# A change to a kernel

A Trainium2 kernel in raw Bass. Each change is traced through the code before it is run; then its result is given, and at the end why.

## The inputs

From the reference program:

~~~python
kernel_name = 'mk_adaln_d1_jaxref_r8_123a10'
~~~

The reference program's inputs, by name, type and shape:

~~~text
L0_attn_x: float32 [2, 1024, 128]
L0_attn_wq: float32 [128, 128]
L0_attn_w_down: float32 [128, 64]
L0_attn_wk_up: float32 [64, 128]
L0_attn_wv_up: float32 [64, 128]
L0_attn_wo: float32 [128, 128]
L0_ffn_Wg: float32 [4, 128, 4]
L0_ffn_bg: float32 [4, 4]
L0_ffn_W1: float32 [4, 128, 512]
L0_ffn_b1: float32 [4, 512]
L0_ffn_W2: float32 [4, 512, 128]
L0_ffn_b2: float32 [4, 128]
L0_c: float32 [2, 128]
L0_wmod: float32 [128, 768]
~~~

## The kernel

This version passes the check below. Parts that the changes do not touch are left out, as marked.

~~~python
import concourse.bass as bass
import numpy as np
from concourse import mybir
from contextlib import ExitStack
F32 = mybir.dt.float32
F32R = mybir.dt.float32r
BF16 = mybir.dt.bfloat16
ALU = mybir.AluOpType
ACT = mybir.ActivationFunctionType
AX = mybir.AxisListType
P = 128
B, T, E = 2, 1024, 128
NH, D = 16, 8
LAT = 64
NE, R, FF = 4, 4, 512
PAGE = 32
TOK = B * T
NT = TOK // P
CH = 512
NCH = TOK // CH
TPC = CH // P
JB = T // P
HG = 4
NG = NH // HG
GROUPS = B * NG
SLOTS = 3
SCALE = float(D) ** -0.5
EPS = 1e-5
Q_PIECE = [0, 0, 1]
K_PIECE = [0, 1, 0]
TERMS = len(Q_PIECE)
HROWS = 32
ROW_MAX = TERMS * D
ROW_PAGE = ROW_MAX + 2
ROW_END = ROW_PAGE + 4
NPAGE = T // PAGE
PPB = P // PAGE
MASKED = -3.0e38
UNITS = [
# ... lines 40 to 50 left out
NU = len(UNITS)
FIRST_UNIT = [0, 3]
LAST_UNIT = [2, NU - 1]
BINS = [
# ... lines 55 to 65 left out
PAIRS = HG // 2
NBINS = len(BINS) * PAIRS
LEAD = 4
TURN_AFTER = 2 * PAIRS
PAIR_HEADS = [2, 0]
BUSY_FIRST, BUSY_LATER = 2, 2
def cut(rows, own_rows, blocks):
    pieces = []
    for at, off, first, width, own, own_first in blocks:
        for r, x, w in ((own_rows, 0 if own_first else width - own, own), (rows, own if own_first else 0, width - own)):
            if w:
                pieces.append((r, at, off + x, first + x, w))
    return pieces
SCORE_PIECES = [cut(ROW_PAGE, ROW_END, [(j, off, q0, nq, P if j // TPC == c else 0, True) for j, off, q0, nq in blocks])
                for c, blocks in UNITS]
BIN_PIECES = [cut(ROW_MAX, ROW_END, [(t, x * keys, k0, keys, P if k0 + keys == (t + 1) * P else 0, False)
                                     for x, (t, k0) in enumerate(blocks)])
              for blocks, keys, _, _ in BINS]
MOST_PIECES = max(len(p) for p in SCORE_PIECES + BIN_PIECES)
class Mem:
    def __init__(self, nc, stack):
        self.nc, self.stack = nc, stack
    def sb(self, name, shape, dt=F32):
        return self.stack.enter_context(self.nc.sbuf_tensor(name, shape, dt))
    def ps(self, name, shape, dt=F32):
        return self.stack.enter_context(self.nc.psum_tensor(name, shape, dt))
    def sem(self, name):
        return self.stack.enter_context(self.nc.semaphore(name))
def adaln_block(nc, w, out):
    with ExitStack() as stack:
        m = Mem(nc, stack)
        m.w, m.out = w, out
        m.qp = nc.dram_tensor("q_rows", (GROUPS, HG, HROWS, T), F32).ap()
        m.kp = nc.dram_tensor("k_rows", (GROUPS, HG, HROWS, T), F32).ap()
        m.x = m.sb("x_sb", [P, NT, E])
        m.ident = m.sb("ident", [P, P])
        m.modc = m.sb("modc", [P, 6, B])
        m.gbd = m.sb("gb_diag", [P, B, P])
        m.wog = m.sb("wog", [P, B, E])
        m.w1_hi = m.sb("w1_hi", [P, NE, FF], F32R)
        m.w1_lo = m.sb("w1_lo", [P, NE, FF], F32R)
        m.w2_hi = m.sb("w2_hi", [P, NE * FF // P, E], F32R)
        m.w2_lo = m.sb("w2_lo", [P, NE * FF // P, E], F32R)
        m.cur = m.sb("cur", [P, NCH, CH])
        m.mv = m.sb("mv", [P, NT, 2])
        m.stats = m.sb("stats", [P, NT, 6])
        m.ve = m.sb("ve", [P, NT, 1])
        m.sd = m.sb("sd", [P, NT, 1])
        m.rstd = m.sb("rstd", [P, NT, 1])
        m.nw = m.sb("nw", [P, NT, 1])
        m.wg = m.sb("wg_sb", [P, R + 1, NE])
        m.bg = m.sb("bg_sb", [P, R + 1, 1, NE])
        m.b1 = m.sb("b1_sb", [P, NE, FF // P])
        m.b2 = m.sb("b2_sb", [P, NE])
        m.tri = m.sb("tri", [P, 2, NE, NE])
        with ExitStack() as upto_attention:
            ma = Mem(nc, upto_attention)
            m.v = ma.sb("v_all", [P, GROUPS, JB, HG * D])
            m.ks = [ma.sb(f"ks{s}", [P, T], F32R) for s in range(SLOTS)]
            m.qs = [ma.sb(f"qs{s}", [P, T], F32R) for s in range(SLOTS)]
            m.qk_in = [ma.sem(f"qk_in{s}") for s in range(SLOTS)]
            m.pieces = [ma.sb(f"pieces_{s}", [P, NCH, 2, CH], F32R) for s in "qk"]
            m.pieces_out = ma.sem("pieces_out")
            with ExitStack() as part:
                prep(nc, m, Mem(nc, part))
            m.ovs = ma.sb("ovs", [P, GROUPS, 2, CH])
            with ExitStack() as part:
                attention(nc, m, Mem(nc, part))
        with ExitStack() as part:
            ffn(nc, m, Mem(nc, part))
def rstd_steps(nc, v, link, var_ok, sqrt_ok, m, tiles=slice(0, NT), turn=0):
    ve, rstd, nw = m.ve[:, tiles, :], m.rstd[:, tiles, :], m.nw[:, tiles, :]
    nc.vector.tensor_scalar(ve, m.mv[:, tiles, 1:2], EPS, None, ALU.add).then_inc(var_ok, 1)
    v.wait_ge(sqrt_ok, turn + 1)
    link(nc.vector.reciprocal(rstd, m.sd[:, tiles, :]))
    link(nc.vector.tensor_tensor(nw, rstd, rstd, ALU.mult))
    link(nc.vector.tensor_tensor(nw, nw, ve, ALU.mult))
    link(nc.vector.tensor_scalar(nw, nw, -0.5, 1.5, ALU.mult, ALU.add))
    link(nc.vector.tensor_tensor(rstd, rstd, nw, ALU.mult))
def load_group(sp, m, g, s):
    for dst, src in ((m.ks[s], m.kp), (m.qs[s], m.qp)):
        sp.dma_start(dst[:, :].bitcast(F32), src[g].rearrange("h r t -> (h r) t")).then_inc(m.qk_in[s], 16)
def prep(nc, m, l):
    w = m.w
    ct, ce, sc = (l.sb(n, [P, B]) for n in ("ct", "ce", "sc"))
    wmod = l.sb("wmod", [P, 6 * E])
    wq, wqs = l.sb("wq", [E, E]), l.sb("wqs", [E, E])
    wd = l.sb("wd", [E, LAT])
    wk, wks = l.sb("wk", [LAT, E]), l.sb("wks", [LAT, E])
    wv = l.sb("wv", [LAT, E])
    wo = l.sb("wo", [E, E])
    cos, sin = l.sb("cos", [P, T]), l.sb("sin", [P, T])
    xn = l.sb("xn", [P, NT, E])
    lat = l.sb("lat", [LAT, 2, CH])
    ga = l.sb("ga", [P, B, E])
    gt, gs = l.sb("gt", [P, B, E]), l.sb("gs", [P, B, E])
    bt, bs = l.sb("bt", [P, B]), l.sb("bs", [P, B])
    rc = [l.sb(f"rc{s}", [P, CH]) for s in "qk"]
    rs = [l.sb(f"rs{s}", [P, CH]) for s in "qk"]
    ro = [l.sb(f"ro{s}", [P, 2, CH]) for s in "qk"]
    pieces = m.pieces
    turned = [l.ps(f"turned{i}", [P, CH]) for i in range(2)]
    pq = [l.ps(f"pq{i}", [P, CH]) for i in range(2)]
    pk = [l.ps(f"pk{i}", [P, CH]) for i in range(2)]
    plat = l.ps("plat", [P, CH])
    pmod = l.ps("pmod", [P, CH])
    in_c, in_mod, in_w, in_tab, in_rows = (l.sem(n) for n in ("in_c", "in_mod", "in_w", "in_tab", "in_rows"))
    in_x = [l.sem(f"in_x{c}") for c in range(NCH)]
    exp_c, silu_c, mods, mod_read = (l.sem(n) for n in ("exp_c", "silu_c", "mods", "mod_read"))
    var_ok, sqrt_ok, xn_ok, turn_ok, h_ok = (l.sem(n) for n in ("var_ok", "sqrt_ok", "xn_ok", "turn_ok", "h_ok"))
    swap_ok, q_ok, lat_ok, lat_sb, k_ok, v_ok, v_sb = (
        l.sem(n) for n in ("swap_ok", "q_ok", "lat_ok", "lat_sb", "k_ok", "v_ok", "v_sb"))
    rot, rot_read = l.sem("rot"), l.sem("rot_read")
    piece0, piece1 = l.sem("piece0"), l.sem("piece1")
    dve, pieces_out = l.sem("dve_prep"), m.pieces_out
    with nc.Block() as block:
        @block.sync
        def _(sp):
            x_dram = w["x"].rearrange("b (t p) e -> p (b t) e", p=P)
            for c in range(NCH):
                sp.dma_start(m.x[:, TPC * c:TPC * (c + 1), :], x_dram[:, TPC * c:TPC * (c + 1), :]).then_inc(in_x[c], 16)
            for rows, dst in ((w["k_rows"], m.kp), (w["q_rows"], m.qp)):
                sp.dma_start(dst.rearrange("g h r t -> (g h) r t")[:, ROW_MAX:HROWS, :],
                             rows.rearrange("(a r) t -> a r t", a=1).broadcast_to([GROUPS * HG, HROWS - ROW_MAX, T]))\
                    .then_inc(in_rows, 16)
            for c in range(NCH):
                b, at = c // 2, slice(CH * (c % 2), CH * (c % 2) + CH)
                for side, (dst, which) in enumerate(((m.qp, Q_PIECE), (m.kp, K_PIECE))):
                    n = 2 * c + side + 1
                    rows = dst[b * NG:(b + 1) * NG].rearrange("g h r t -> (g h) r t")
                    sp.wait_ge(piece0, n)
                    sp.wait_ge(piece1, n)
                    for term, x in enumerate(which):
                        sp.dma_start(rows[:, D * term:D * (term + 1), at],
                                     pieces[side][:, c, x, :].bitcast(F32)).then_inc(pieces_out, 16)
                if c == 1:
                    sp.wait_ge(in_rows, 32)
                    sp.wait_ge(pieces_out, 16 * 4 * TERMS)
                    load_group(sp, m, 0, 0)
                    load_group(sp, m, 1, 1)
        @block.scalar
        def _(act):
            act.dma_start(ct[:, :], w["c"]).then_inc(in_c, 16)
            act.dma_start(wmod[:, :], w["wmod"]).then_inc(in_mod, 16)
            act.dma_start(m.ident[:, :], w["ident"]).then_inc(in_mod, 16)
            for dst, name in ((wq, "wq"), (wd, "w_down"), (wk, "wk_up"), (wv, "wv_up"), (wo, "wo")):
                act.dma_start(dst[:, :], w[name]).then_inc(in_w, 16)
            act.dma_start(cos[:, :], w["cos"]).then_inc(in_tab, 16)
            act.dma_start(sin[:, :], w["sin"]).then_inc(in_tab, 16)
            act.wait_ge(in_c, 16)
            nc.scalar.activation(ce[:, :], ct[:, :], ACT.Exp, scale=-1.0).then_inc(exp_c, 1)
            act.wait_ge(var_ok, 1)
            nc.scalar.activation(m.sd[:, :, :], m.ve[:, :, :], ACT.Sqrt).then_inc(sqrt_ok, 1)
            def hidden(c):
                b = c // 2
                act.wait_ge(turn_ok, c + 1)
                nc.scalar.activation(m.cur[:, c, :], turned[c % 2][:, :], ACT.Identity,
                                     bias=m.modc[:, 0, b:b + 1], scale=m.modc[:, 1, b:b + 1]).then_inc(h_ok, 1)
            def first_piece(c, side):
                act.wait_ge(rot, 2 * c + side + 1)
                nc.scalar.activation(pieces[side][:, c, 0, :], ro[side][:, c % 2, :], ACT.Copy).then_inc(piece0, 1)
            act.wait_ge(mod_read, 1)
            hidden(0)
            for c in range(NCH + 1):
                if c < NCH:
                    act.wait_ge(lat_ok, c + 1)
                    nc.scalar.activation(lat[:, c % 2, :], plat[0:LAT, :], ACT.Copy).then_inc(lat_sb, 1)
                if c + 1 < NCH:
                    hidden(c + 1)
                if c >= 1:
                    first_piece(c - 1, 0)
                    first_piece(c - 1, 1)
                if c < NCH:
                    b, j = c // 2, TPC * (c % 2)
                    act.wait_ge(v_ok, c + 1)
                    nc.scalar.activation(m.v[:, b * NG:(b + 1) * NG, j:j + TPC, :],
                                         pmod[:, :].rearrange("p (j g r) -> p g j r", j=TPC, g=NG),
                                         ACT.Copy).then_inc(v_sb, 1)
        @block.gpsimd
        def _(pool):
            for c in range(NCH):
                for side in range(2):
                    pool.wait_ge(piece0, 2 * c + side + 1)
                    nc.gpsimd.tensor_tensor(pieces[side][:, c, 1, :], ro[side][:, c % 2, :], pieces[side][:, c, 0, :],
                                            ALU.subtract).then_inc(piece1, 1)
        @block.vector
        def _(v):
            links = [0]
            def link(ins):
                links[0] += 1
                ins.then_inc(dve, 1)
                v.wait_ge(dve, links[0])
            for c in range(NCH):
                v.wait_ge(in_x[c], 16)
                for t in range(TPC * c, TPC * c + TPC):
                    s = nc.vector.bn_stats(m.stats[:, t, :], m.x[:, t, :])
                if c == 1:
                    v.wait_ge(exp_c, 1)
                    link(nc.vector.tensor_scalar(ce[:, :], ce[:, :], 1.0, None, ALU.add))
                    link(nc.vector.reciprocal(ce[:, :], ce[:, :]))
                    nc.vector.tensor_tensor(sc[:, :], ct[:, :], ce[:, :], ALU.mult).then_inc(silu_c, 1)
            link(s)
            for t in range(NT):
                s = nc.vector.bn_aggr(m.mv[:, t, :], m.stats[:, t, :])
            link(s)
            rstd_steps(nc, v, link, var_ok, sqrt_ok, m)
            v.wait_ge(mods, 1)
            link(nc.vector.tensor_copy(m.modc[:, :, :], pmod[:, 0:6 * B].rearrange("p (i b) -> p i b", b=B)))
            for i in (1, 4):
                s = nc.vector.tensor_scalar(m.modc[:, i, :], m.modc[:, i, :], 1.0, None, ALU.add)
            s.then_inc(mod_read, 1)
            for c in range(NCH):
                for t in range(TPC * c, TPC * c + TPC):
                    s = nc.vector.tensor_scalar(xn[:, t, :], m.x[:, t, :], m.mv[:, t, 0:1], m.rstd[:, t, :],
                                                ALU.subtract, ALU.mult)
                s.then_inc(xn_ok, 1)
                if c == 0:
                    v.wait_ge(in_w, 80)
                    for dst, src in ((wqs, wq), (wks, wk)):
                        pd, ps = (a[:, :].rearrange("p (i two) -> p i two", two=2) for a in (dst, src))
                        nc.vector.tensor_scalar(pd[:, :, 0:1], ps[:, :, 1:2], -1.0, None, ALU.mult)
                        s = nc.vector.tensor_copy(pd[:, :, 1:2], ps[:, :, 0:1])
                    s.then_inc(swap_ok, 1)
                    nc.vector.tensor_copy(ga[:, :, :], pmod[:, E:E + B * E].rearrange("p (b e) -> p b e", b=B))\
                        .then_inc(mod_read, 1)
            v.wait_ge(in_tab, 32)
            for c in range(NCH):
                tab = slice(CH * (c % 2), CH * (c % 2) + CH)
                for side, (ready, pp) in enumerate(((q_ok, pq), (k_ok, pk))):
                    n = 2 * c + side
                    v.wait_ge(ready, c + 1)
# ... lines 297 to 304 left out
            for g, t, s in ((ga[:, :, :], gt[:, :, :], gs[:, :, :]), (m.modc[:, 5, :], bt[:, :], bs[:, :])):
                link(nc.vector.tensor_scalar(t, g, -1.0, None, ALU.mult))
                link(nc.vector.tensor_tensor(t, t, g, ALU.max))
                link(nc.vector.tensor_scalar(t, t, 0.25, None, ALU.max))
                link(nc.vector.tensor_scalar(s, g, 0.0, 2.0, ALU.is_ge, ALU.mult))
                link(nc.vector.tensor_scalar(s, s, -1.0, None, ALU.add))
                link(nc.vector.tensor_tensor(t, t, s, ALU.mult))
            for b in range(B):
                nc.vector.tensor_tensor(m.wog[:, b, :], wo[:, :], gt[:, b, :], ALU.mult)
                nc.vector.tensor_scalar(m.gbd[:, b, :], m.ident[:, :], bt[:, b:b + 1], None, ALU.mult)
        @block.tensor
        def _(pe):
            pe.wait_ge(silu_c, 1)
            pe.wait_ge(in_mod, 32)
            for i in range(6):
                nc.tensor.matmul(pmod[:, i * B:(i + 1) * B], wmod[:, i * E:(i + 1) * E], sc[:, :], start=True, stop=True)
            for b in range(B):
                mm = nc.tensor.matmul(pmod[:, E + b * E:E + (b + 1) * E], sc[:, b:b + 1].broadcast_to([P, P]),
                                      wmod[:, 2 * E:3 * E], start=True, stop=True)
            mm.then_inc(mods, 1)
            def turn(c):
                pe.wait_ge(xn_ok, c + 1)
                if c >= 2:
                    pe.wait_ge(h_ok, c - 1)
                for i in range(TPC):
                    mm = nc.tensor.transpose(turned[c % 2][:, i * P:(i + 1) * P], xn[:, TPC * c + i, :], m.ident[:, :])
                mm.then_inc(turn_ok, 1)
            turn(0)
            pe.wait_ge(swap_ok, 1)
            for c in range(NCH):
                pe.wait_ge(h_ok, c + 1)
                if c >= 1:
                    pe.wait_ge(lat_sb, c)
                nc.tensor.matmul(plat[0:LAT, :], wd[:, :], m.cur[:, c, :], start=True, stop=True).then_inc(lat_ok, 1)
                if c + 1 < NCH:
                    turn(c + 1)
                if c >= 1:
                    pe.wait_ge(rot_read, 2 * c)
                nc.tensor.matmul(pq[0][:, :], wq[:, :], m.cur[:, c, :], start=True, stop=True)
                nc.tensor.matmul(pq[1][:, :], wqs[:, :], m.cur[:, c, :], start=True, stop=True).then_inc(q_ok, 1)
                pe.wait_ge(lat_sb, c + 1)
                nc.tensor.matmul(pk[0][:, :], wk[:, :], lat[:, c % 2, :], start=True, stop=True)
                nc.tensor.matmul(pk[1][:, :], wks[:, :], lat[:, c % 2, :], start=True, stop=True).then_inc(k_ok, 1)
                if c == 0:
                    pe.wait_ge(mod_read, 2)
                if c >= 1:
                    pe.wait_ge(v_sb, c)
                for i in range(TPC):
                    mm = nc.tensor.matmul(pmod[:, i * P:(i + 1) * P], lat[:, c % 2, i * P:(i + 1) * P], wv[:, :],
                                          start=True, stop=True)
                mm.then_inc(v_ok, 1)
def attention(nc, m, l):
    ST_RING, PROBS, MX_RING = 3, 3, 2
    probs = [l.sb(f"probs{s}", [P, HG, CH]) for s in range(PROBS)]
    vs = [l.sb(f"vs{s}", [P, JB, HG, 32]) for s in range(SLOTS)]
    mcol = [l.sb(f"mcol{s}", [P, HG, 12]) for s in range(2)]
    mpc = l.sb("mpc", [P, HG, 2, JB])
    mrow = l.sb("mrow", [HG * 2 * JB, P])
    w1_raw = l.sb("w1_raw", [P, NE, FF])
    w2_raw = l.sb("w2_raw", [P, NE * FF // P, E])
    rec = l.sb("rec", [P, 2, NH, 1])
    att = l.sb("att", [P, 2, NH, D])
    att_t = l.sb("att_t", [P, 2, P])
    xn = w1_raw[:, :, :].rearrange("p e (t x) -> p (e t) x", x=E)
    st = l.ps("st", [P, ST_RING, CH])
    ov = l.ps("ov", [P, CH])
    mx = l.ps("mx", [P, MX_RING, PAIRS, CH])
    mrow_in = [l.sem(f"mrow_in{s}") for s in range(SLOTS)]
    st_done, exp_done, pv_done, ov_read = (l.sem(n) for n in ("st_done", "exp_done", "pv_done", "ov_read"))
    bin_full, bin_read, mchain = (l.sem(n) for n in ("bin_full", "bin_read", "mchain"))
    vs_init, vs_ok, w_in, w_hi, w_lo, small_in = (
        l.sem(n) for n in ("vs_init", "vs_ok", "w_in", "w_hi", "w_lo", "small_in"))
    heads_ok, rec_ok, att_ok, back_ok, att_sb, add_ok, x_ok = (
        l.sem(n) for n in ("heads_ok", "rec_ok", "att_ok", "back_ok", "att_sb", "add_ok", "x_ok"))
    dve, var_ok, sqrt_ok, xn_ok, ht_ok, h_ok = (
        l.sem(n) for n in ("dve_proj", "var2_ok", "sqrt2_ok", "xn2_ok", "ht_ok", "h2_ok"))
    CHAIN = 3
    STEPS = GROUPS * NU
    MAXIMA = NBINS * GROUPS + GROUPS
    FIRST_TILE = STEPS - NU - LEAD + 2
    heads, turned, added = [mx[:, i, 0, :] for i in range(2)], mx[:, 0, 1, 0:P], mx[:, 1, 1, 0:E]
    def batch_tiles(b):
        return slice(JB * b, JB * (b + 1))
    def uses(g):
        return g // SLOTS + 1
    def bin_at(g, n):
        return n if g == 0 else NBINS + (NBINS + 1) * (g - 1) + n + (n >= TURN_AFTER)
    def turn_at(g):
        return NBINS + (NBINS + 1) * g + (TURN_AFTER if g + 1 < GROUPS else 0)
    def turn_due(m_unit):
        g, u = divmod(m_unit, NU)
        return g - 1 if 1 <= g <= GROUPS and u == TURN_AFTER // PAIRS - 1 else None
    with nc.Block() as block:
        @block.sync
        def _(sp):
            def max_rows(g):
                s = g % SLOTS
                sp.wait_ge(bin_read, turn_at(g) + 1)
                for h in range(HG):
                    n = 2 * JB
                    sp.dma_start(m.qs[s][HROWS * h + ROW_MAX:HROWS * h + ROW_MAX + 2, :].bitcast(F32),
                                 mrow[n * h:n * (h + 1), :]).then_inc(mrow_in[s], 16)
            sp.dma_start(w1_raw[:, :, :], m.w["W1"].rearrange("e h f -> h e f")).then_inc(w_in, 16)
            sp.dma_start(w2_raw[:, :, :], m.w["W2"].rearrange("e (c f) h -> f (e c) h", f=P)).then_inc(w_in, 16)
            sp.dma_start(m.wg[:, 0:R, :], m.w["Wg"]).then_inc(small_in, 16)
            sp.dma_start(m.wg[:, R:R + 1, :], m.w["Wg"][:, R - 1:R, :]).then_inc(small_in, 16)
            sp.dma_start(m.bg[:, 0:R, :, :], m.w["bg"]).then_inc(small_in, 16)
            sp.dma_start(m.bg[:, R:R + 1, :, :], m.w["bg"][:, R - 1:R, :, :]).then_inc(small_in, 16)
            sp.dma_start(m.b1[:, :, :], m.w["b1"]).then_inc(small_in, 16)
            sp.dma_start(m.b2[:, :], m.w["b2"]).then_inc(small_in, 16)
            sp.dma_start(m.tri[:, :, :, :], m.w["tri"]).then_inc(small_in, 16)
            load_group(sp, m, 2, 2)
            sp.wait_ge(m.pieces_out, 16 * NCH * 2 * TERMS)
            for g in range(GROUPS):
                max_rows(g)
                if g >= 1 and g + 2 < GROUPS:
                    sp.wait_ge(st_done, HG * NU * g)
                    load_group(sp, m, g + 2, (g + 2) % SLOTS)
            sp.wait_ge(small_in, 112)
        @block.gpsimd
        def _(pool):
            def stage(g):
                s = g % SLOTS
                nc.gpsimd.tensor_copy(vs[s][:, :, :, 0:D],
                                      m.v[:, g, :, :].rearrange("p j (h d) -> p j h d", d=D)).then_inc(vs_ok, 1)
            def take_apart(g):
                mc = mcol[g % 2]
                nm = mc[:, :, 0:JB]
                hi, lo = mpc[:, :, 0, :], mpc[:, :, 1, :]
                pool.wait_ge(mchain, CHAIN * g + 1)
                if g >= 1:
                    pool.wait_ge(bin_full, turn_at(g - 1) + 1)
                nc.gpsimd.tensor_copy(hi.bitcast(F32R), nm).then_inc(mchain, 1)
                pool.wait_ge(mchain, CHAIN * g + 2)
                nc.gpsimd.tensor_tensor(lo.bitcast(F32R), nm, hi, ALU.subtract).then_inc(mchain, 1)
            for s in range(SLOTS):
                nc.gpsimd.memset(vs[s][:, :, :, :], 0.0).then_inc(vs_init, 1)
            pool.wait_ge(vs_init, SLOTS)
            for s in range(SLOTS):
                nc.gpsimd.memset(vs[s][:, :, :, D:D + 1], 1.0).then_inc(vs_init, 1)
            pool.wait_ge(vs_init, 2 * SLOTS)
            stage(0)
            stage(1)
            stage(2)
            take_apart(0)
            pool.wait_ge(w_in, 32)
            for e in range(NE):
                c = slice(e * FF // P, (e + 1) * FF // P)
                nc.gpsimd.tensor_copy(m.w1_hi[:, e, :], w1_raw[:, e, :])
                nc.gpsimd.tensor_copy(m.w2_hi[:, c, :], w2_raw[:, c, :]).then_inc(w_hi, 1)
                pool.wait_ge(w_hi, e + 1)
                nc.gpsimd.tensor_tensor(m.w1_lo[:, e, :], w1_raw[:, e, :], m.w1_hi[:, e, :], ALU.subtract)
                nc.gpsimd.tensor_tensor(m.w2_lo[:, c, :], w2_raw[:, c, :], m.w2_hi[:, c, :],
                                        ALU.subtract).then_inc(w_lo, 1)
            for g in range(1, GROUPS):
                take_apart(g)
                if g + 2 < GROUPS:
                    pool.wait_ge(pv_done, NU * g)
                    stage(g + 2)
        @block.scalar
        def _(act):
            def exps(k, h):
                u = k % NU
                n = sum(b[3] for b in UNITS[u][1])
                act.wait_ge(st_done, HG * k + h + 1)
                if h == 0 and k >= PROBS:
                    act.wait_ge(pv_done, k + 1 - PROBS)
                nc.scalar.activation(probs[k % PROBS][:, h, 0:n], st[:, (HG * k + h) % ST_RING, 0:n], ACT.Exp,
                                     scale=SCALE).then_inc(exp_done, 1)
            def keep_output(k):
                g, u = divmod(k, NU)
                c = UNITS[u][0]
                act.wait_ge(pv_done, k + 1)
                nc.scalar.activation(m.ovs[:, g, c, :], ov[:, :], ACT.Copy).then_inc(ov_read, 1)
            for k in range(STEPS):
                for h in range(HG):
                    exps(k, h)
                if k >= 1 and (k - 1) % NU in LAST_UNIT:
                    keep_output(k - 1)
            keep_output(STEPS - 1)
            for b in range(B):
                act.wait_ge(var_ok, b + 1)
                nc.scalar.activation(m.sd[:, batch_tiles(b), :], m.ve[:, batch_tiles(b), :], ACT.Sqrt).then_inc(sqrt_ok, 1)
            for c in range(NCH):
                b = c // 2
                act.wait_ge(ht_ok, c + 1)
                nc.scalar.activation(m.cur[:, c, :], st[:, c % ST_RING, :], ACT.Identity,
                                     bias=m.modc[:, 3, b:b + 1], scale=m.modc[:, 4, b:b + 1]).then_inc(h_ok, 1)
        @block.vector
        def _(v):
            def read_bin(g, n):
                b, pair = divmod(n, PAIRS)
                blocks, keys, slot, step = BINS[b]
                at = bin_at(g, n)
                v.wait_ge(bin_full, at + 1)
                if n == 0 and g >= 2:
                    v.wait_ge(mchain, CHAIN * (g - 1))
                nc.vector.tensor_reduce(mcol[g % 2][:, PAIR_HEADS[pair]:PAIR_HEADS[pair] + 2, slot:slot + step * (len(blocks) - 1) + 1:step],
                                        mx[:, at % MX_RING, :, 0:len(blocks) * keys].rearrange("p h (b k) -> p h b k", k=keys),
                                        AX.X, ALU.max, negate=True).then_inc(bin_read, 1)
            def keep_rows(g):
                at = turn_at(g)
                v.wait_ge(bin_full, at + 1)
                if g >= 1:
                    v.wait_ge(mrow_in[(g - 1) % SLOTS], 16 * HG * uses(g - 1))
                nc.vector.tensor_copy(mrow[:, :], mx[0:HG * 2 * JB, at % MX_RING, 0, 0:P]).then_inc(bin_read, 1)
            def merge(g):
                mc = mcol[g % 2]
                v.wait_ge(bin_read, bin_at(g, NBINS - 1) + 1)
                nc.vector.tensor_tensor(mc[:, :, 4:8], mc[:, :, 4:8], mc[:, :, 8:12], ALU.min).then_inc(mchain, 1)
# ... lines 515 to 524 left out
            def link(ins):
                links[0] += 1
                ins.then_inc(dve, 1)
                v.wait_ge(dve, links[0])
            def divide(t):
                v.wait_ge(heads_ok, t + 1)
                if t >= 2:
                    v.wait_ge(back_ok, t - 1)
                o = heads[t % 2].rearrange("p (h r) -> p h r", r=32)
                nc.vector.reciprocal(rec[:, t % 2, :, :], o[:, :, D:D + 1]).then_inc(rec_ok, 1)
                v.wait_ge(rec_ok, t + 1)
                nc.vector.tensor_tensor(att[:, t % 2, :, :], o[:, :, 0:D],
                                        rec[:, t % 2, :, :].broadcast_to([P, NH, D]), ALU.mult).then_inc(att_ok, 1)
            def keep_turned(t):
                v.wait_ge(back_ok, t + 1)
                if t >= 2:
                    v.wait_ge(add_ok, t - 1)
                nc.vector.tensor_copy(att_t[:, t % 2, :], turned).then_inc(att_sb, 1)
            def residual(t):
                v.wait_ge(add_ok, t + 1)
                nc.vector.tensor_tensor(m.x[:, t, :], m.x[:, t, :], added, ALU.add).then_inc(x_ok, 1)
                v.wait_ge(x_ok, t + 1)
                return nc.vector.bn_stats(m.stats[:, t, :], m.x[:, t, :])
            def moments(t):
                return nc.vector.bn_aggr(m.mv[:, t, :], m.stats[:, t, :])
            def norm(b):
                for t in range(JB * b, JB * (b + 1)):
                    last = moments(t)
                link(last)
                rstd_steps(nc, v, link, var_ok, sqrt_ok, m, batch_tiles(b), b)
                v.wait_ge(w_lo, NE)
                for c in range(2 * b, 2 * b + 2):
                    for t in range(TPC * c, TPC * c + TPC):
                        last = nc.vector.tensor_scalar(xn[:, t, :], m.x[:, t, :], m.mv[:, t, 0:1], m.rstd[:, t, :],
                                                       ALU.subtract, ALU.mult)
                    last.then_inc(xn_ok, 1)
            for step in range(NT + 2):
                if step < NT:
                    divide(step)
                if 1 <= step <= NT:
                    keep_turned(step - 1)
                if 2 <= step:
                    last = residual(step - 2)
                if step == JB + 4:
                    link(last)
                    norm(0)
            link(last)
            norm(1)
        @block.tensor
        def _(pe):
            def score_room(k, h):
                g, u = divmod(k, NU)
                n = HG * k + h
                if u == 0:
                    pe.wait_ge(m.qk_in[g % SLOTS], 32 * uses(g))
                    pe.wait_ge(mrow_in[g % SLOTS], 16 * HG * uses(g))
                if n >= ST_RING:
                    pe.wait_ge(exp_done, n + 1 - ST_RING)
            def score(k, h, x):
                g, u = divmod(k, NU)
                s, n, r0, c = g % SLOTS, HG * k + h, HROWS * h, UNITS[u][0]
                rows, j, off, q, w = SCORE_PIECES[u][x]
                mm = nc.tensor.matmul(st[:, n % ST_RING, off:off + w], m.ks[s][r0:r0 + rows, j * P:(j + 1) * P],
                                      m.qs[s][r0:r0 + rows, c * CH + q:c * CH + q + w], start=True, stop=True)
                if x == len(SCORE_PIECES[u]) - 1:
                    mm.then_inc(st_done, 1)
            def bin_room(g, n):
                at = bin_at(g, n)
                if n == 0:
                    pe.wait_ge(m.qk_in[g % SLOTS], 32 * uses(g))
                if at >= MX_RING:
                    pe.wait_ge(bin_read, at + 1 - MX_RING)
            def bin_piece(g, n, x):
                s, at = g % SLOTS, bin_at(g, n)
                b, pair = divmod(n, PAIRS)
                rows, t, off, k0, w = BIN_PIECES[b][x]
                for i in range(2):
                    r0 = HROWS * (PAIR_HEADS[pair] + i)
                    mm = nc.tensor.matmul(mx[:, at % MX_RING, i, off:off + w], m.qs[s][r0:r0 + rows, t * P:(t + 1) * P],
                                          m.ks[s][r0:r0 + rows, k0:k0 + w], start=True, stop=True)
                if x == len(BIN_PIECES[b]) - 1:
                    mm.then_inc(bin_full, 1)
            def fill_bin(g, n):
                bin_room(g, n)
                for x in range(len(BIN_PIECES[n // PAIRS])):
                    bin_piece(g, n, x)
            def keep_busy(k, slot):
                keys = m.ks[k // NU % SLOTS]
                for i in range(BUSY_FIRST if k < NU else BUSY_LATER):
                    nc.tensor.matmul(mx[:, slot, i, :], keys[:, 0:P], keys[:, 0:CH], start=True, stop=True)
            def quad(k, pair):
                g, u = divmod(k + NU + LEAD, NU)
                n = PAIRS * u + pair
                if g < GROUPS:
                    bin_room(g, n)
                    if pair == 1:
                        keep_busy(k, bin_at(g, n) % MX_RING)
                score_room(k, 2 * pair + 1)
                for x in range(MOST_PIECES):
                    for h in (2 * pair, 2 * pair + 1):
                        if x < len(SCORE_PIECES[k % NU]):
                            score(k, h, x)
                    if g < GROUPS and x < len(BIN_PIECES[n // PAIRS]):
                        bin_piece(g, n, x)
            def weigh(k):
                g, u = divmod(k, NU)
                s = g % SLOTS
                c, blocks = UNITS[u]
                pe.wait_ge(exp_done, HG * (k + 1))
                if u == 0:
                    pe.wait_ge(vs_ok, g + 1)
                if u in FIRST_UNIT and 2 * g + c > 0:
                    pe.wait_ge(ov_read, 2 * g + c)
                for j, off, q0, nq in blocks:
                    for h in range(HG):
                        mm = nc.tensor.matmul(ov[32 * h:32 * h + 32, q0:q0 + nq],
                                              vs[s][:, j, h, :], probs[k % PROBS][:, h, off:off + nq],
                                              start=u in FIRST_UNIT, stop=u in LAST_UNIT,
                                              skip_group_check=True)
                mm.then_inc(pv_done, 1)
            def turn_maxima(g):
                at = turn_at(g)
                pe.wait_ge(mchain, CHAIN * (g + 1))
                pe.wait_ge(bin_read, at + 1 - MX_RING)
                nc.tensor.transpose(mx[0:HG * 2 * JB, at % MX_RING, 0, 0:P],
                                    mpc[:, :, :, :].rearrange("p h c t -> p (h c t)"),
                                    m.ident[:, :]).then_inc(bin_full, 1)
# ... lines 652 to 662 left out
            def back(t):
                pe.wait_ge(att_ok, t + 1)
                if t >= 1:
                    pe.wait_ge(att_sb, t)
                nc.tensor.transpose(turned, att[:, t % 2, :, :].rearrange("p h d -> p (h d)"),
                                    m.ident[:, :]).then_inc(back_ok, 1)
            def wo(t):
                pe.wait_ge(att_sb, t + 1)
                if t >= 1:
                    pe.wait_ge(x_ok, t)
                nc.tensor.matmul(added, att_t[:, t % 2, :], m.wog[:, t // JB, :], start=True, stop=True).then_inc(add_ok, 1)
            def project(step):
                if 0 <= step < NT:
                    to_tokens(step)
                if 1 <= step <= NT:
                    back(step - 1)
                if 2 <= step:
                    wo(step - 2)
            def normed(c):
                pe.wait_ge(xn_ok, c + 1)
                if c >= ST_RING:
                    pe.wait_ge(h_ok, c - ST_RING + 1)
                for i in range(TPC):
                    mm = nc.tensor.transpose(st[:, c % ST_RING, i * P:(i + 1) * P], xn[:, TPC * c + i, :], m.ident[:, :])
                mm.then_inc(ht_ok, 1)
            for unit in range(NU + LEAD):
                for pair in range(PAIRS):
                    fill_bin(unit // NU, PAIRS * (unit % NU) + pair)
                if turn_due(unit) is not None:
                    turn_maxima(turn_due(unit))
            for k in range(STEPS):
                for pair in range(PAIRS):
                    quad(k, pair)
                if turn_due(k + NU + LEAD) is not None:
                    turn_maxima(turn_due(k + NU + LEAD))
                if k >= 1:
                    weigh(k - 1)
                project(k - FIRST_TILE)
            weigh(STEPS - 1)
            pe.wait_ge(exp_done, HG * STEPS)
            for step in range(STEPS - FIRST_TILE, NT + 2):
                project(step)
                if step == JB + 5:
                    normed(0)
                    normed(1)
            normed(2)
            normed(3)
def ffn(nc, m, l):
    Q = FF // P
    K = NE * Q
    CHUNKS = R * NCH
    N = CHUNKS * K
    AHEAD, RING = 3, 4
    m.gates = nc.dram_tensor("gate_rows", (2, NE * TPC, P), F32).ap()
    cur_hi = l.sb("cur_hi", [P, NCH, CH], F32R)
    cur_lo = l.sb("cur_lo", [P, NCH, CH], F32R)
    gel = [l.sb(f"gel{i}", [P, CH]) for i in range(RING)]
    gel_hi = [l.sb(f"gel_hi{i}", [P, CH], F32R) for i in range(RING)]
    gel_lo = [l.sb(f"gel_lo{i}", [P, CH], F32R) for i in range(RING)]
    cwb = [l.sb(f"cwb{i}", [P, NE, CH]) for i in range(2)]
    part = l.sb("part", [P, 2, CH])
    log = l.sb("log", [P, TPC, NE])
    ge, gt = l.sb("at_least", [P, TPC, NE, NE]), l.sb("above", [P, TPC, NE, NE])
# ... lines 726 to 733 left out
    cur_ok, hi_ok, hid_ok, gel_ok, lo_ok, y_ok = (
        l.sem(n) for n in ("cur_ok", "hi_ok", "hid_ok", "gel_ok", "lo_ok", "y_ok"))
    log_ok, gap_ok, th_ok, cw_ok, turn_ok, cwt_ok, part_ok, add_ok, chain = (
        l.sem(n) for n in ("log_ok", "gap_ok", "th_ok", "cw_ok", "pcw_ok", "cwt_ok", "part_ok", "addf_ok", "chain"))
    gate_out = l.sem("gate_out")
    gate_in = [l.sem(f"gate_in{i}") for i in range(2)]
    last_ok, out_ok, stored = (l.sem(n) for n in ("last_ok", "out_ok", "stored"))
    LINKS = 10
    def split_step(n):
        return n // K, n % K // Q, n % Q
    LOGITS, RANKS, TANH, WEIGHTS, TURN, KEEP = [-26], [-25, -23, -22, -21], [-20], [-19], [-18], [-17]
    LAST = [28]
    EARLY = min(LOGITS)
    def due(steps, n, first=0):
        return [(k, x) for k in range(first, CHUNKS) for x, at in enumerate(steps) if K * k + at == n]
    def last_bank(c):
        return pcw if c % 2 else plog
    with nc.Block() as block:
        @block.tensor
        def _(pe):
            def up(n):
# ... lines 755 to 758 left out
                if n >= RING:
                    pe.wait_ge(gel_ok, n - RING + 1)
                f = slice(q * P, (q + 1) * P)
                h = hid[n % RING][:, :]
                nc.tensor.matmul(h, m.w1_hi[:, e, f], cur_hi[:, c, :], start=True, stop=False)
                nc.tensor.matmul(h, m.w1_hi[:, e, f], cur_lo[:, c, :], start=False, stop=False)
                nc.tensor.matmul(h, m.w1_lo[:, e, f], cur_hi[:, c, :], start=False, stop=True).then_inc(hid_ok, 1)
            def down(n):
                k, e, q = split_step(n)
                if q == 0 and NE * k + e >= 2:
                    pe.wait_ge(part_ok, NE * k + e - 1)
                pe.wait_ge(lo_ok, n + 1)
                o, x, first, last = y[e % 2][:, :], e * Q + q, q == 0, q == Q - 1
                nc.tensor.matmul(o, m.w2_hi[:, x, :], gel_hi[n % RING][:, :], start=first, stop=False)
                nc.tensor.matmul(o, m.w2_lo[:, x, :], gel_hi[n % RING][:, :], start=False, stop=False)
                nc.tensor.matmul(o, m.w2_hi[:, x, :], gel_lo[n % RING][:, :], start=False, stop=last).then_inc(y_ok, 1)
            def logits(k):
                r, c = divmod(k, NCH)
                if r >= 1:
                    pe.wait_ge(add_ok, NE * (k - NCH + 1))
                if k >= 1:
                    pe.wait_ge(chain, LINKS * (k - 1) + 1)
                for i in range(TPC):
                    mm = nc.tensor.matmul(plog[:, i * NE:(i + 1) * NE], m.cur[:, c, i * P:(i + 1) * P],
                                          m.wg[:, r, :], start=True, stop=True)
                mm.then_inc(log_ok, 1)
            def turn(k):
                pe.wait_ge(cw_ok, k + 1)
                if k >= 1:
                    pe.wait_ge(cwt_ok, k)
                nc.tensor.transpose(pcw[0:NE * TPC, 0:P], cw[:, :, :].rearrange("p e t -> p (e t)"),
                                    m.ident[:, :]).then_inc(turn_ok, 1)
            def last(c):
                pe.wait_ge(add_ok, NE * (CHUNKS - NCH + c + 1))
# ... lines 793 to 802 left out
            def events(n):
                for k, _ in due(LOGITS, n):
                    logits(k)
                for k, _ in due(TURN, n):
                    turn(k)
                for k, _ in due(LAST, n, CHUNKS - NCH):
                    last(k - (CHUNKS - NCH))
# ... lines 810 to 820 left out
        @block.scalar
        def _(act):
            def gelu(n):
                k, e, q = split_step(n)
                act.wait_ge(hid_ok, n + 1)
                if n >= RING:
                    act.wait_ge(y_ok, n - RING + 1)
                bias = m.b1[:, e, q:q + 1]
                nc.scalar.activation(gel[n % RING][:, :], hid[n % RING][:, :], ACT.Gelu_apprx_tanh, bias=bias)
                nc.scalar.activation(gel_hi[n % RING][:, :], hid[n % RING][:, :], ACT.Gelu_apprx_tanh,
                                     bias=bias).then_inc(gel_ok, 1)
            def tanh(k):
                act.wait_ge(gap_ok, k + 1)
                nc.scalar.activation(th[:, :, :], gap[:, :, :], ACT.Tanh).then_inc(th_ok, 1)
            def keep(k):
                act.wait_ge(turn_ok, k + 1)
                if k >= 1:
                    act.wait_ge(gate_out, 16 * k)
                nc.scalar.activation(cwt[:, :], pcw[0:NE * TPC, 0:P], ACT.Copy).then_inc(cwt_ok, 1)
            def events(n):
                for k, _ in due(TANH, n):
                    tanh(k)
                for k, _ in due(KEEP, n):
                    keep(k)
            nc.scalar.activation(cur_hi[:, 0, :], m.cur[:, 0, :], ACT.Copy).then_inc(hi_ok, 1)
            gelu(0)
            for n in range(EARLY, 0):
                events(n)
            for n in range(N):
                if n + 1 < N:
                    gelu(n + 1)
                events(n)
        @block.vector
        def _(v):
            def low(n):
                v.wait_ge(gel_ok, n + 1)
                nc.vector.tensor_tensor(gel_lo[n % RING][:, :], gel[n % RING][:, :], gel_hi[n % RING][:, :],
                                        ALU.subtract).then_inc(lo_ok, 1)
            def linker(k, at):
                at = [at]
                def link(ins):
                    at[0] += 1
                    ins.then_inc(chain, 1)
                    v.wait_ge(chain, LINKS * k + at[0])
                return link
            def ranks(k, stage):
                link = linker(k, [0, 3, 5, 7][stage])
                if stage == 0:
                    v.wait_ge(log_ok, k + 1)
                    link(nc.vector.tensor_tensor(log[:, :, :], plog[:, 0:TPC * NE].rearrange("p (t e) -> p t e", e=NE),
                                                 m.bg[:, k // NCH, :, :].broadcast_to([P, TPC, NE]), ALU.add))
# ... lines 872 to 880 left out
                if stage == 2:
                    link(nc.vector.tensor_reduce(rank[:, :, :], ge[:, :, :, :], AX.X, ALU.add))
                    nc.vector.tensor_scalar(half[:, :, :], rank[:, :, :], 1.5, 0.5, ALU.is_lt, ALU.mult)
                    link(nc.vector.tensor_scalar(hdiff[:, :, :], rank[:, :, :], 0.5, None, ALU.is_lt))
                if stage == 3:
                    link(nc.vector.tensor_tensor(hdiff[:, :, :], hdiff[:, :, :], half[:, :, :], ALU.subtract))
                    link(nc.vector.tensor_tensor(dl[:, :, :], hdiff[:, :, :], log[:, :, :], ALU.mult))
                    nc.vector.tensor_reduce(gap[:, :, :], dl[:, :, :], AX.X, ALU.add).then_inc(gap_ok, 1)
            def weights(k):
                link = linker(k, LINKS - 1)
                v.wait_ge(th_ok, k + 1)
                if k >= 1:
                    v.wait_ge(turn_ok, k)
                by_token = cw[:, :, :].rearrange("p e t -> p t e")
                link(nc.vector.tensor_tensor(by_token, hdiff[:, :, :], th[:, :, :].broadcast_to([P, TPC, NE]),
                                             ALU.mult))
                nc.vector.tensor_tensor(by_token, by_token, half[:, :, :], ALU.add).then_inc(cw_ok, 1)
            def combine(k, e):
                n = NE * k + e
                v.wait_ge(y_ok, Q * (n + 1))
                if e == 0:
                    v.wait_ge(gate_in[k % 2], 16 * (k // 2 + 1))
                if n >= 2:
                    v.wait_ge(add_ok, n - 1)
                nc.vector.scalar_tensor_tensor(out=part[:, e % 2, :], in0=y[e % 2][:, :], scalar=m.b2[:, e:e + 1],
                                               in1=cwb[k % 2][:, e, :], op0=ALU.add, op1=ALU.mult).then_inc(part_ok, 1)
            def result(c):
                v.wait_ge(last_ok, c + 1)
                xs = m.x[:, TPC * c:TPC * (c + 1), :]
                nc.vector.tensor_tensor(xs, xs, last_bank(c)[:, :].rearrange("p (t e) -> p t e", e=E),
                                        ALU.add).then_inc(out_ok, 1)
            def events(n):
                for k, stage in due(RANKS, n):
                    ranks(k, stage)
                for k, _ in due(WEIGHTS, n):
                    weights(k)
                for k, _ in due(LAST, n - 1, CHUNKS - NCH):
                    result(k - (CHUNKS - NCH))
# ... lines 919 to 931 left out
            result(NCH - 1)
        @block.gpsimd
        def _(pool):
            def parts(k):
                c = k % NCH
                nc.gpsimd.tensor_copy(cur_hi[:, c, :], m.cur[:, c, :]).then_inc(hi_ok, 1)
                pool.wait_ge(hi_ok, k + 1)
                nc.gpsimd.tensor_tensor(cur_lo[:, c, :], m.cur[:, c, :], cur_hi[:, c, :],
                                        ALU.subtract).then_inc(cur_ok, 1)
            pool.wait_ge(cur_ok, 1)
            for c in range(1, NCH):
                parts(c)
            for k in range(CHUNKS):
                c = k % NCH
                for e in range(NE):
                    n = NE * k + e
                    pool.wait_ge(part_ok, n + 1)
                    if n >= 1:
                        pool.wait_ge(add_ok, n)
                    nc.gpsimd.tensor_tensor(m.cur[:, c, :], m.cur[:, c, :], part[:, e % 2, :],
                                            ALU.add).then_inc(add_ok, 1)
                if k + NCH < CHUNKS:
                    pool.wait_ge(add_ok, n + 1)
                    parts(k + NCH)
        @block.sync
        def _(sp):
            def spread(k):
                s = k % 2
                sp.wait_ge(cwt_ok, k + 1)
                if k >= 2:
                    sp.wait_ge(gate_in[s], 16 * (k // 2))
                sp.dma_start(m.gates[s], cwt[:, :]).then_inc(gate_out, 16)
                sp.wait_ge(gate_out, 16 * (k + 1))
                if k >= 2:
                    sp.wait_ge(part_ok, NE * (k - 1))
                sp.dma_start(cwb[s][:, :, :].rearrange("p e n -> p (e n)"),
                             m.gates[s].rearrange("(a r) p -> a (r p)", a=1).broadcast_to([P, NE * CH]))\
                    .then_inc(gate_in[s], 16)
            for k in range(CHUNKS):
                spread(k)
            for c in range(NCH):
                sp.wait_ge(out_ok, c + 1)
                sp.dma_start(m.out.rearrange("b (t p) e -> p (b t) e", p=P)[:, TPC * c:TPC * (c + 1), :],
                             m.x[:, TPC * c:TPC * (c + 1), :]).then_inc(stored, 16)
            sp.wait_ge(stored, 16 * NCH)
def constants():
    inv = 1.0 / 10000.0 ** (np.arange(0, D, 2, dtype=np.float32) / D)
    ang = np.outer(np.arange(T, dtype=np.float32), inv)
    pair = np.arange(P) % D // 2
    page = np.arange(T) // PAGE % PPB
    own = np.arange(PPB)[:, None]
    k_rows = np.zeros((HROWS - ROW_MAX, T), np.float32)
    k_rows[0:2] = 1.0
    k_rows[2:2 + PPB] = page[None, :] == own
    q_rows = np.zeros((HROWS - ROW_MAX, T), np.float32)
    q_rows[2:2 + PPB] = np.where(page[None, :] < own, MASKED, 0.0)
    j, e = np.arange(NE)[None, :], np.arange(NE)[:, None]
    return {
        "cos": np.ascontiguousarray(np.cos(ang).T[pair]),
        "sin": np.ascontiguousarray(np.sin(ang).T[pair]),
        "ident": np.eye(P, dtype=np.float32),
        "k_rows": k_rows,
# ... lines 994 to 996 left out
_INS = {
# ... lines 998 to 1001 left out
def kernel(**inputs):
# ... lines 1003 to 1008 left out
    given["Wg"] = np.ascontiguousarray(given["Wg"].transpose(1, 0, 2))
    given["bg"] = np.ascontiguousarray(np.broadcast_to(given["bg"][None, :, None, :], (P, R, 1, NE)))
    given["b1"] = np.ascontiguousarray(given["b1"].reshape(NE, FF // P, P).transpose(2, 0, 1))
    given["b2"] = np.ascontiguousarray(given["b2"].T)
    for name, a in {**given, **constants()}.items():
        arrays[f"in_{name}"] = a
        dram[name] = nc.dram_tensor(f"in_{name}", a.shape, mybir.dt.from_np(a.dtype), kind="ExternalInput").ap()
    out = nc.dram_tensor("out", (B, T, E), F32, kind="ExternalOutput").ap()
# ... lines 1017 to 1019 left out
~~~

## The check

Each version is built for the chip and then run in the instruction-level simulator with its race detector on. The run must end, and the outputs must be finite and agree with the reference within bounds. A version can fail by a data race, a semaphore race, a deadlock, NaN or inf, wrong values, a read of memory that it has not written, or a refusal by the build. The simulator fills memory that was never written with NaN and refuses most reads of bytes that still belong to an earlier tile. The race detector takes semaphore waits and drains, with what follows from them, as order. Queue order serves between TensorE's matmuls and transposes, except in the row-tile case below; on another engine it does not order a compute instruction's write after an earlier compute instruction's read, whatever the distance. It also counts as data races, when nothing orders them, two engines on one PSUM bank and 32-partition quadrant, reads included; two matmuls from different row tiles of one tiling mode into one bank and quadrant; and two Pool instructions in which different Q7 cores both read or both write the same 16 partitions, the cores being counted from each operand's start partition. A wait on an engine's compute instruction covers its earlier compute instructions. Most reads of SBUF or PSUM bytes last written under another tensor's name are refused, padding included.

## Change 1, to the kernel above

~~~diff
--- before.py
+++ after.py
@@ -133,15 +133,19 @@
                 attention(nc, m, Mem(nc, part))
         with ExitStack() as part:
             ffn(nc, m, Mem(nc, part))
-def rstd_steps(nc, v, link, var_ok, sqrt_ok, m, tiles=slice(0, NT), turn=0):
+def rstd_steps(nc, v, link, var_ok, root_ok, m, tiles, turn):
     ve, rstd, nw = m.ve[:, tiles, :], m.rstd[:, tiles, :], m.nw[:, tiles, :]
     nc.vector.tensor_scalar(ve, m.mv[:, tiles, 1:2], EPS, None, ALU.add).then_inc(var_ok, 1)
-    v.wait_ge(sqrt_ok, turn + 1)
-    link(nc.vector.reciprocal(rstd, m.sd[:, tiles, :]))
+    v.wait_ge(root_ok, turn + 1)
     link(nc.vector.tensor_tensor(nw, rstd, rstd, ALU.mult))
     link(nc.vector.tensor_tensor(nw, nw, ve, ALU.mult))
     link(nc.vector.tensor_scalar(nw, nw, -0.5, 1.5, ALU.mult, ALU.add))
     link(nc.vector.tensor_tensor(rstd, rstd, nw, ALU.mult))
+def root_step(nc, act, var_ok, log_ok, root_ok, m, tiles, turn):
+    act.wait_ge(var_ok, turn + 1)
+    nc.scalar.activation(m.sd[:, tiles, :], m.ve[:, tiles, :], ACT.Ln).then_inc(log_ok, 1)
+    act.wait_ge(log_ok, turn + 1)
+    nc.scalar.activation(m.rstd[:, tiles, :], m.sd[:, tiles, :], ACT.Exp, scale=-0.5).then_inc(root_ok, 1)
 def load_group(sp, m, g, s):
     for dst, src in ((m.ks[s], m.kp), (m.qs[s], m.qp)):
         sp.dma_start(dst[:, :].bitcast(F32), src[g].rearrange("h r t -> (h r) t")).then_inc(m.qk_in[s], 16)
@@ -172,7 +176,8 @@
     in_c, in_mod, in_w, in_tab, in_rows = (l.sem(n) for n in ("in_c", "in_mod", "in_w", "in_tab", "in_rows"))
     in_x = [l.sem(f"in_x{c}") for c in range(NCH)]
     exp_c, silu_c, mods, mod_read = (l.sem(n) for n in ("exp_c", "silu_c", "mods", "mod_read"))
-    var_ok, sqrt_ok, xn_ok, turn_ok, h_ok = (l.sem(n) for n in ("var_ok", "sqrt_ok", "xn_ok", "turn_ok", "h_ok"))
+    var_ok, ln_ok, root_ok, xn_ok, turn_ok, h_ok = (
+        l.sem(n) for n in ("var_ok", "ln_ok", "root_ok", "xn_ok", "turn_ok", "h_ok"))
     swap_ok, q_ok, lat_ok, lat_sb, k_ok, v_ok, v_sb = (
         l.sem(n) for n in ("swap_ok", "q_ok", "lat_ok", "lat_sb", "k_ok", "v_ok", "v_sb"))
     rot, rot_read = l.sem("rot"), l.sem("rot_read")
@@ -214,8 +219,7 @@
             act.dma_start(sin[:, :], w["sin"]).then_inc(in_tab, 16)
             act.wait_ge(in_c, 16)
             nc.scalar.activation(ce[:, :], ct[:, :], ACT.Exp, scale=-1.0).then_inc(exp_c, 1)
-            act.wait_ge(var_ok, 1)
-            nc.scalar.activation(m.sd[:, :, :], m.ve[:, :, :], ACT.Sqrt).then_inc(sqrt_ok, 1)
+            root_step(nc, act, var_ok, ln_ok, root_ok, m, slice(0, NT), 0)
             def hidden(c):
                 b = c // 2
                 act.wait_ge(turn_ok, c + 1)
@@ -268,7 +272,7 @@
             for t in range(NT):
                 s = nc.vector.bn_aggr(m.mv[:, t, :], m.stats[:, t, :])
             link(s)
-            rstd_steps(nc, v, link, var_ok, sqrt_ok, m)
+            rstd_steps(nc, v, link, var_ok, root_ok, m, slice(0, NT), 0)
             v.wait_ge(mods, 1)
             link(nc.vector.tensor_copy(m.modc[:, :, :], pmod[:, 0:6 * B].rearrange("p (i b) -> p i b", b=B)))
             for i in (1, 4):
@@ -376,8 +380,8 @@
         l.sem(n) for n in ("vs_init", "vs_ok", "w_in", "w_hi", "w_lo", "small_in"))
     heads_ok, rec_ok, att_ok, back_ok, att_sb, add_ok, x_ok = (
         l.sem(n) for n in ("heads_ok", "rec_ok", "att_ok", "back_ok", "att_sb", "add_ok", "x_ok"))
-    dve, var_ok, sqrt_ok, xn_ok, ht_ok, h_ok = (
-        l.sem(n) for n in ("dve_proj", "var2_ok", "sqrt2_ok", "xn2_ok", "ht_ok", "h2_ok"))
+    dve, var_ok, ln_ok, root_ok, xn_ok, ht_ok, h_ok = (
+        l.sem(n) for n in ("dve_proj", "var2_ok", "ln2_ok", "root2_ok", "xn2_ok", "ht_ok", "h2_ok"))
     CHAIN = 3
     STEPS = GROUPS * NU
     MAXIMA = NBINS * GROUPS + GROUPS
@@ -483,8 +487,7 @@
                     keep_output(k - 1)
             keep_output(STEPS - 1)
             for b in range(B):
-                act.wait_ge(var_ok, b + 1)
-                nc.scalar.activation(m.sd[:, batch_tiles(b), :], m.ve[:, batch_tiles(b), :], ACT.Sqrt).then_inc(sqrt_ok, 1)
+                root_step(nc, act, var_ok, ln_ok, root_ok, m, batch_tiles(b), b)
             for c in range(NCH):
                 b = c // 2
                 act.wait_ge(ht_ok, c + 1)
@@ -551,7 +554,7 @@
                 for t in range(JB * b, JB * (b + 1)):
                     last = moments(t)
                 link(last)
-                rstd_steps(nc, v, link, var_ok, sqrt_ok, m, batch_tiles(b), b)
+                rstd_steps(nc, v, link, var_ok, root_ok, m, batch_tiles(b), b)
                 v.wait_ge(w_lo, NE)
                 for c in range(2 * b, 2 * b + 2):
                     for t in range(TPC * c, TPC * c + TPC):
@@ -691,13 +694,13 @@
                 if turn_due(unit) is not None:
                     turn_maxima(turn_due(unit))
             for k in range(STEPS):
-                for pair in range(PAIRS):
-                    quad(k, pair)
+                quad(k, 0)
+                project(k - FIRST_TILE)
+                quad(k, 1)
                 if turn_due(k + NU + LEAD) is not None:
                     turn_maxima(turn_due(k + NU + LEAD))
                 if k >= 1:
                     weigh(k - 1)
-                project(k - FIRST_TILE)
             weigh(STEPS - 1)
             pe.wait_ge(exp_done, HG * STEPS)
             for step in range(STEPS - FIRST_TILE, NT + 2):
~~~

### Trace

1. The hunks, in order.
   - `rstd_steps`: the Sqrt wait becomes `root_ok`; the reciprocal from `m.sd` goes; the defaults for `tiles` and `turn` go.
   - New `root_step`: ScalarE Ln from `m.ve` to `m.sd`, then Exp at scale -0.5 from `m.sd` to `m.rstd`; semaphores `var_ok`, `log_ok`, `root_ok`.
   - `prep`: `sqrt_ok` becomes `ln_ok` and `root_ok`; the scalar and vector callers follow.
   - `attention`: the same with "ln2_ok" and "root2_ok"; the scalar loop over `b` calls `root_step`.
   - The tensor loop: `project(k - FIRST_TILE)` moves from after `weigh(k - 1)` to between `quad(k, 0)` and `quad(k, 1)`. Touched: mx banks, `ovs`, `att`, `att_t`.

2. Semaphore values in `prep`. DVE writes `ve` and raises `var_ok` to 1. ACT waits `var_ok` >= 1, runs Ln, raises `ln_ok` to 1, waits for 1, runs Exp, raises `root_ok` to 1. DVE waits `root_ok` >= 1. Each has one incrementing engine. In `attention`, turn 0 uses the value 1 and turn 1 the value 2; the second `var_ok` increment comes from `norm(1)`, after `norm(0)` has passed `root_ok` >= 1. Each threshold is met by one particular increment.

3. Does the Exp read `m.sd` before the Ln has landed? Both are on ScalarE, and queue order alone would not suffice. `act.wait_ge(log_ok, turn + 1)` stands between them, on an increment attached to the Ln itself. Closed.

4. Who writes `m.rstd` before the first DVE read? The first `link(nc.vector.tensor_tensor(nw, rstd, rstd, ALU.mult))` follows `v.wait_ge(root_ok, turn + 1)`, and the Exp wrote exactly `m.rstd[:, tiles, :]`. The removed reciprocal was the only other first writer. The second link reads `ve`, written by DVE itself; its order comes through `var_ok`, ACT and `root_ok`. The `links` counter grows inside `link`, so one link fewer shifts no constant. The later in-place write to `rstd` follows a link.

5. Can ACT overwrite `m.rstd` while DVE still reads it? In `prep` it is a first write. In `attention`, batch 0 is tiles 0 to 7 and batch 1 tiles 8 to 15, so the turn 1 Exp writes other bytes than `norm(0)`'s normalization reads. The reads in `prep` lie in an earlier Block: they lead through `xn_ok`, `turn_ok`, `h_ok` and the projections to the `pieces` DMAs on which attention depends. ACT itself waits in `prep` on `turn_ok` up to 4, which PE raises after `xn_ok` 4. That orders the reads before any later ACT write.

6. Values and legality. exp(-0.5 ln v) is v to the power -1/2, the quantity the reciprocal of sqrt(v) gave. `ve` is variance plus 1e-5, so Ln gets a positive input. The Newton step `1.5 - 0.5 * rstd^2 * ve` still follows and squares a small relative error. Per the Trainium skill's ScalarE page, Ln and Exp are ordinary ACTIVATE functions, with loading of the needed tables placed by the compiler's back end. Operands are fp32 in SBUF, with an immediate scale as in the earlier `ACT.Exp, scale=-1.0`. Both printed callers pass `tiles` and `turn`.

7. The moved `project`. PAIRS is 2, so `quad(k, 0)` and `quad(k, 1)` are the old pair loop. FIRST_TILE is STEPS - NU - LEAD + 2. Bins in `quad` need k + NU + LEAD < STEPS, so the last is at k = FIRST_TILE - 3. The last `turn_maxima` has u = 1 with quotient GROUPS, at k = STEPS + 1 - NU - LEAD = FIRST_TILE - 1. The first real project is at k = FIRST_TILE, so it still follows on PE. Negative steps run nothing.

8. Does step 0 take an mx bank before `keep_rows(7)` has read it? `to_tokens` is left out, so its wait cannot be read. The pieces that formerly stood between, `quad(k, 1)` and `weigh(k - 1)` at k = FIRST_TILE, contain no `bin_read` wait: bins are over, `score_room` waits on `exp_done`, and on loads at u = 0, and `weigh` on `exp_done`, `vs_ok` or `ov_read`. No wait visibly guarding mx is lost by the move.

9. Does `to_tokens` lose an order on `m.ovs`? NU is set in left-out lines; eleven lines and the causal widths (1280 columns then 3328, at 512 a unit) suggest 10, giving STEPS = 80 and FIRST_TILE = 68. Then k = 76 is step 8, the first batch 1 tile, needing group 7 chunk 0, kept after `weigh(72)`, `ov_read` 15. `weigh(73)`, issued at k = 74, already has `pe.wait_ge(ov_read, 15)`. Step 0 needs chunk 0 of groups 0 to 3, long covered. Step 11 at k = 79 is still chunk 0; chunk 1 begins at step 12, after the loop, where nothing moved.

10. Can the earlier project stall PE for ever? Take step 8 at k = 76. `back(7)` waits `att_ok` 8, from `divide(7)`, and `att_sb` 7, from `keep_turned(6)`; both are in DVE step 7. `wo(6)` waits `att_sb` 7 and `x_ok` 6, from `residual(5)`, also DVE step 7. DVE step 7 needs only project(7). An `ov_read` of 15 needs exps through 73 and `weigh(72)`, all issued by then. Nothing waits on `quad(76, 1)` or `weigh(75)`.

11. The last trip, step 11 at k = 79: `back(10)` and `wo(9)` need DVE steps up to 10. DVE enters `norm(0)` only at step 12, where it waits `root_ok` from ACT, queued after `keep_output(79)`. That output needs `weigh(79)`, issued before project(12). PE then reaches project(12), and project(13) needs `divide(12)` and `keep_turned(11)`, both ahead of `norm(0)`. `normed(0)` waits `xn_ok` 1, which then comes. No cycle.

12. PE neighbours. `quad(k, 1)` still has `score_room(k, 3)`, waiting `exp_done` 4k + 1, met by ACT after `st_done` from `quad(k, 0)`; ACT needs `weigh(k - 3)`, already issued. Scores write st and project writes mx, so no shared bank arises between 32-row score tiles and the full-height matmuls.

13. Weighing. No fault appears. The riskiest new access is DVE's read of `m.rstd` now written by ScalarE, closed by `v.wait_ge(root_ok, turn + 1)`; the moved project is next, its mx guard lying in an unseen `to_tokens`, though the move drops no such wait. The version is expected to pass.

Verdict before the run: it passes the check (chance of passing: 89 in 100).

### Result

The version passed the check. It also gave the right result on a Trainium2 chip.

## Why change 1 passed

A near version was refused by the build:

~~~text
AssertionError: tensor_scalar on nc.gpsimd: op0=pow and op1=bypass must each be one of bypass, add, subtract, mult, max, min, is_equal, is_gt, is_ge, is_le, is_lt, the Pool engine's TENSOR_SCALAR op set (neuron-cc: NCC_IXCG966 "Instruction engine check failed (Pool)"; a bit-vector op pair is a Vector-engine-only form there, NCC_IBIR766). not_equal and the bit-vector ops run on nc.vector.tensor_scalar; divide, pow, mod and abs_max on neither engine's tensor_scalar
  line 129, in adaln_block: prep(nc, m, Mem(nc, part))
  line 243, in prep: @block.gpsimd
  line 245, in _: root_step(nc, pool, var_ok, root_ok, m, slice(0, NT), 0)
[cut]
~~~

From that version to this one (the hunks that bear on the fault; 3 others are left out):

~~~diff
--- before.py
+++ after.py
@@ -141,7 +142,9 @@
     link(nc.vector.tensor_scalar(nw, nw, -0.5, 1.5, ALU.mult, ALU.add))
     link(nc.vector.tensor_tensor(rstd, rstd, nw, ALU.mult))
-def root_step(nc, pool, var_ok, root_ok, m, tiles, turn):
-    pool.wait_ge(var_ok, turn + 1)
-    nc.gpsimd.tensor_scalar(m.rstd[:, tiles, :], m.ve[:, tiles, :], -0.5, None, ALU.pow).then_inc(root_ok, 1)
+def root_step(nc, act, var_ok, log_ok, root_ok, m, tiles, turn):
+    act.wait_ge(var_ok, turn + 1)
+    nc.scalar.activation(m.sd[:, tiles, :], m.ve[:, tiles, :], ACT.Ln).then_inc(log_ok, 1)
+    act.wait_ge(log_ok, turn + 1)
+    nc.scalar.activation(m.rstd[:, tiles, :], m.sd[:, tiles, :], ACT.Exp, scale=-0.5).then_inc(root_ok, 1)
 def load_group(sp, m, g, s):
     for dst, src in ((m.ks[s], m.kp), (m.qs[s], m.qp)):
@@ -216,4 +220,5 @@
             act.wait_ge(in_c, 16)
             nc.scalar.activation(ce[:, :], ct[:, :], ACT.Exp, scale=-1.0).then_inc(exp_c, 1)
+            root_step(nc, act, var_ok, ln_ok, root_ok, m, slice(0, NT), 0)
             def hidden(c):
                 b = c // 2
@@ -243,5 +248,4 @@
         @block.gpsimd
         def _(pool):
-            root_step(nc, pool, var_ok, root_ok, m, slice(0, NT), 0)
             for c in range(NCH):
                 for side in range(2):
@@ -462,6 +466,4 @@
                     pool.wait_ge(pv_done, NU * g)
                     stage(g + 2)
-            for b in range(B):
-                root_step(nc, pool, var_ok, root_ok, m, batch_tiles(b), b)
         @block.scalar
         def _(act):
@@ -485,4 +487,6 @@
                     keep_output(k - 1)
             keep_output(STEPS - 1)
+            for b in range(B):
+                root_step(nc, act, var_ok, ln_ok, root_ok, m, batch_tiles(b), b)
             for c in range(NCH):
                 b = c // 2
~~~

The change could most easily have broken in the new `root_step`, which has to raise `ve` to the power -1/2 on an engine that offers the operation. The near version did it with one `nc.gpsimd.tensor_scalar(..., -0.5, None, ALU.pow)`. The build refused that: the message gives Pool's TENSOR_SCALAR op set, which has no `pow`, and adds that `pow` runs on neither engine's `tensor_scalar`. It names `root_step` as called from `prep`'s gpsimd block.

This version calls `root_step` from the scalar blocks instead. It writes `ACT.Ln` into `m.sd`, then `ACT.Exp` with `scale=-0.5` into `m.rstd`. The skill's ScalarE page lists both functions as ACTIVATE functions, and exp(-0.5 ln v) is the same power.

Splitting one instruction into two creates a read after a write on one engine. `act.wait_ge(log_ok, turn + 1)`, on the Ln's own increment, orders it. `v.wait_ge(root_ok, turn + 1)` then orders the DVE read after the Exp. A version without either wait was not run.

The deciding rule, the op set, comes from the message. The moved `project` keeps its own waits; that no guard in `to_tokens` was needed in the old place is not visible in print.

The trace in hindsight. The forecast was right. Steps 3, 4 and 6 decided it: the Ln-to-Exp wait, the `root_ok` wait before DVE's read, and operations legal on ScalarE. Step 10 is too broad: "Nothing waits on `quad(76, 1)` or `weigh(75)`". ACT's `exps(76, 2)` waits for `st_done` 307, which `quad(76, 1)` raises, and `exps(78, 0)` waits for `pv_done` 76, from `weigh(75)`. Step 8's own chain is free of both, so the conclusion stands. The other recounted numbers hold, with `FIRST_TILE` 68 if NU is 10. Step 9 guessed NU; steps 8 to 11 rested on the unprinted `to_tokens`. The pass settles the doubt over the moved `project` for this build under the check; the chip run separately gave the right result.

To carry over. When a root or power is rewritten, check that the new ALU operation is in that engine's op set for that instruction, and where one instruction becomes two on ScalarE, check for a wait on the first one's increment before the second reads its result.
